# A change to a kernel

A Trainium2 kernel in raw Bass. Each change is traced through the code before it is run; then its result is given, and at the end why.

## The inputs

From the reference program:

~~~python
kernel_name = 'mk_hybrid_d1_jaxref_r8_8d0e67'
~~~

The reference program's inputs, by name, type and shape:

~~~text
L0_attn_a_x: float32 [1, 2048, 256]
L0_attn_a_Wq: float32 [256, 256]
L0_attn_a_Wk: float32 [64, 256]
L0_attn_a_Wv: float32 [64, 256]
L0_attn_a_Wo: float32 [256, 256]
L0_attn_a_bo: float32 [256]
L0_attn_a_q_norm_w: float32 [16]
L0_attn_a_k_norm_w: float32 [16]
L0_attn_b_Wa: float32 [256, 256]
L0_attn_b_Wx: float32 [256, 256]
L0_attn_b_ba: float32 [256]
L0_attn_b_bx: float32 [256]
L0_attn_b_Lam: float32 [256]
L0_ffn_gate_weight: float32 [64, 256]
L0_ffn_Wg: float32 [64, 176, 256]
L0_ffn_Wu: float32 [64, 176, 256]
L0_ffn_Wd: float32 [64, 256, 176]
L0_ffn_Sg: float32 [352, 256]
L0_ffn_Su: float32 [352, 256]
L0_ffn_Sd: float32 [256, 352]
~~~

## The kernel

This version passes the check below. Parts that the changes do not touch are left out, as marked.

~~~python
from contextlib import ExitStack
import numpy as np
import concourse.bass as bass
from concourse import mybir
F32 = mybir.dt.float32
BF16 = mybir.dt.bfloat16
U32 = mybir.dt.uint32
I32 = mybir.dt.int32
ALU = mybir.AluOpType
ACT = mybir.ActivationFunctionType
AX = mybir.AxisListType
P = 128
T, C = 2048, 256
NT = T // P
CT = 4
NC = NT // CT
CW = CT * P
CH = C // P
H, G, D = 16, 4, 16
HG = H // G
QK = H + G
NPART = 6
SOFT_CAP = 50.0
E, M, CAP, TOPK, NGRP, TOPG = 64, 176, 96, 6, 8, 3
MH = M // 2
MS = 352
# ... lines 27 to 32 stand in the diff
VCOL = C + E
NACC = 4
YROWS = NACC * T + E
NXP = 2
K0 = NC - 1
QR = 24
BIG, YBIG = 8192.0, 16384.0
GATES = (0, 2, 1, 3)
ZW = 688
VW = 32
LN_EPS, RMS_EPS = 1e-5, 1e-6
def constants():
    p = np.arange(P)
    ident = np.eye(P)
    before = (p[:, None] < p[None, :]) * 1.0
    neg = np.where(p[:, None] > p[None, :], -1e30, 0.0)
    wide = np.zeros((P, 2 * P))
    wide[:, P] = 1.0
    tail = np.where(p[:, None] > np.arange(NT)[None, :], np.exp(-SOFT_CAP), 0.0)
    tail[NT:] = 0.0
    e = np.arange(E)[None, :]
    base = np.broadcast_to(BIG - CAP * e, (P, E))
    lastv = YBIG - (NACC * T + p[:, None] - p[:, None] % NACC)
    ycode = YBIG - NACC * (P * np.arange(NT)[None, :] + p[:, None])
    ybase = np.broadcast_to(YBIG + np.arange(EH)[None, :] % NACC, (P, EH))
    tok = P * np.arange(NT)[None, :] + p[:, None] + 1.0
    parts = [ident, before, neg, wide, tail, base, lastv, ycode, ybase, tok]
    at, where = 0, {}
    for name, a in zip(("ident", "before", "neg", "wide", "tail", "base", "lastv", "ycode", "ybase", "tok"), parts):
        where[name] = (at, at + a.shape[1])
        at += a.shape[1]
# ... lines 64 to 70 left out
def hybrid_kernel(nc, x_d, wqkv_d, wo_d, bo_d, nw_d, gate_d, wgu_d, wd_d, sgu_d, sd_d, wab_d, bab_d,
                  const_d, cs_d, out_d, where):
    with ExitStack() as whole:
        def sem(name):
            return whole.enter_context(nc.semaphore(name))
        def keep(name, shape, dt=F32):
            return whole.enter_context(nc.sbuf_tensor(name, shape, dt))
        buf_d = [nc.dram_tensor(f"expert_in{f}", [E * CAP, RW], F32).ap() for f in range(2)]
        y_d = [nc.dram_tensor(f"expert_out{f}", [YROWS, C], F32).ap() for f in range(2)]
        buf_e = [b.rearrange("(e s) c -> s e c", s=CAP) for b in buf_d]
        xn_d = nc.dram_tensor("normed", [T, C], F32).ap()
        PS = whole.enter_context(nc.psum_tensor("PS", [P, 8, 512], F32))
        X = keep("X", [P, NT, C])
        xnT = keep("xnT", [P, CH, CW])
# ... lines 85 to 93 left out
        sd = keep("sd", [P, SC, C])
# ... lines 95 to 113 left out
        sth = keep("sth", [P, 2, CW])
        sact = keep("sact", [P, SC, CW])
        shared_space = keep("shared_space", [P, NT * QK * D])
        qk = shared_space[:].rearrange("p (t h d) -> p t h d", t=NT, h=QK)
        def routing_space(i, n):
            return shared_space[:, i * CT * E:(i + n) * CT * E].rearrange("p (r e) -> p r e", r=CT)
        ex, wsel, slot, nov, val = (routing_space(i, 1) for i in range(5))
        tw = routing_space(5, 2)
        sta = shared_space[:, 7 * CT * E:7 * CT * E + CW]
        def const(name):
            return consts[:, where[name][0]:where[name][1]]
        x_loaded = [sem(f"x_loaded{c}") for c in range(NC)]
        c_loaded, w_loaded, r_loaded, bo_loaded, wo_loaded, presets, zero_ready = map(
            sem, ("c_loaded", "w_loaded", "r_loaded", "bo_loaded", "wo_loaded", "presets", "zero_ready"))
        xna_ready, xnaT_psum, xnaT_ready, qkv_psum, qkv_copied, bias_added, sums_psum, vrep_ready = map(
            sem, ("xna_ready", "xnaT_psum", "xnaT_ready", "qkv_psum", "qkv_copied", "bias_added", "sums_psum", "vrep_ready"))
        early_exps, early_sel, early_tw, early_tanh = map(sem, ("early_exps", "early_sel", "early_tw", "early_tanh"))
        bab_loaded, wab_loaded = map(sem, ("bab_loaded", "wab_loaded"))
        tails_psum, tails_ready, parts_ready, spare_psum, spare_taken = map(
            sem, ("tails_psum", "tails_ready", "parts_ready", "spare_psum", "spare_taken"))
        scores_ready, tanh_done, exp_done, probs_used, av_copied = map(
            sem, ("scores_ready", "tanh_done", "exp_done", "probs_used", "av_copied"))
        cleared, weights2_loaded, out_stored = map(sem, ("cleared", "weights2_loaded", "out_stored"))
        rows_ready, rowsT_psum, rowsT_ready, logits_psum, shifted_ready, exps_ready = map(
            sem, ("rows_ready", "rowsT_psum", "rowsT_ready", "logits_psum", "shifted_ready", "exps_ready"))
        sel_ready, place_psum, placed, routed, tw_ready, tw_psum, last_taken, wov_copied = map(
            sem, ("sel_ready", "place_psum", "placed", "routed", "tw_ready", "tw_psum", "last_taken", "wov_copied"))
        shared_psum, shared_tanh, shared_act, shared_out, shared_added = map(
            sem, ("shared_psum", "shared_tanh", "shared_act", "shared_out", "shared_added"))
        dispatched = [sem(f"dispatched{i}") for i in range(NXP)]
# ... lines 144 to 149 stand in the diff
        y_sent = [sem(f"y_sent{i}") for i in range(EU)]
        y_ld = [sem(f"y_loaded{i}") for i in range(CT)]
        late_ld = [[sem(f"late_loaded{c}_{i}") for i in range(CT)] for c in range(NC)]
        late_psum, late_summed = map(sem, ("late_psum", "late_summed"))
        o95_loaded, sum_psum, combined = map(sem, ("o95_loaded", "sum_psum", "combined"))
        xr_ready, xrT_psum, xrT_ready, gates_psum, gates_tanh, decay_ready, square_ready = map(
            sem, ("xr_ready", "xrT_psum", "xrT_ready", "gates_psum", "gates_tanh", "decay_ready", "square_ready"))
        root_ready, input_ready, state_ready, state_psum, x3_ready, lam_abs, lam_exp = map(
            sem, ("root_ready", "input_ready", "state_ready", "state_psum", "x3_ready", "lam_abs", "lam_exp"))
        def bcast(ap, axis, shape):
            return ap.unsqueeze(axis).to_broadcast(shape)
        def row_statistics(dve, c):
            for r in range(CT):
                dve.bn_stats(st[:, r, :], X[:, c * CT + r, :])
            dve.drain()
            for r in range(CT):
                dve.bn_aggr(mv[:, r, :], st[:, r, :])
            dve.drain()
            dve.tensor_scalar(ve[:], mv[:, :, 1], LN_EPS, None, ALU.add)
            dve.drain()
            dve.tensor_scalar(rstd[:].bitcast(I32), ve[:].bitcast(I32), -0.5, float(0x5F3759DF), ALU.mult, ALU.add)
            dve.tensor_scalar(ve[:], ve[:], -0.5, None, ALU.mult)
            dve.drain()
            for _ in range(3):
                dve.tensor_tensor(nt[:], rstd[:], rstd[:], ALU.mult)
                dve.drain()
                dve.tensor_tensor(nt[:], nt[:], ve[:], ALU.mult)
                dve.drain()
                dve.scalar_tensor_tensor(rstd[:], nt[:], 1.5, rstd[:], ALU.add, ALU.mult)
# ... lines 179 to 185 left out
        def best_experts(dve):
            dve.tensor_reduce(gs[:, :, 0:NGRP], ex.rearrange("p r (g e) -> p r g e", g=NGRP), AX.X, ALU.max)
            dve.tensor_reduce(rsum[:], ex, AX.X, ALU.add)
# ... lines 189 to 219 left out
        def counted(dve, counts):
            dve.tensor_tensor(slot, counts[:, 0:CT * E].rearrange("p (r e) -> p r e", r=CT), bcast(run[:], 1, [P, CT, E]), ALU.add)
            dve.drain()
            return dve.tensor_tensor(run[:], run[:], counts[:, CT * E:(CT + 1) * E], ALU.add)
        def slot_values(dve, k):
            b, c = k % NXP, k % NC
            dve.scalar_tensor_tensor(nov, slot, CAP - 1.5, selb[:], ALU.is_lt, ALU.mult)
# ... lines 227 to 237 left out
        def destination_rows(dve, k):
            return dve.tensor_scalar(didx[k % NXP][:], v8[:, :, 0:TOPK], -1.0, BIG, ALU.mult, ALU.add)
# ... lines 240 to 243 left out
        def dispatch_rows(pool, k):
# ... lines 245 to 247 left out
            for r in range(CT):
                for j in range(TOPK):
                    pool.indirect_dma_start(
                        out=buf_d[f], out_offset=bass.IndirectOffsetOnAxis(ap=didx[b][:, r, j:j + 1], axis=0),
                        in_=xp[b][:, r, :], in_offset=None, bounds_check=E * CAP - 1, oob_is_err=False)\
                        .then_inc(dispatched[b], 16)
        def store_normed(sp, k):
            sp.wait_ge(rows_ready, k + 1)
            sp.dma_start(xn_d.rearrange("(i p) c -> p i c", p=P)[:, (k % NC) * CT:(k % NC + 1) * CT, :],
                         xp[k % NXP][:, :, 0:C]).then_inc(stored[k % NXP], 16)
        with ExitStack() as ctx:
# ... lines 259 to 278 left out
            QT = sb("QT", [NPART * D, QR, CW], BF16)
# ... lines 280 to 282 left out
            PR = sb("PR", [P, 3, HG, CW])
            av = sb("av", [P, 2, CW])
# ... lines 285 to 305 left out
            def _(sp):
# ... lines 307 to 324 left out
                for k in range(K0):
                    store_normed(sp, k)
                sp.wait_ge(cleared, 64)
            @block.gpsimd
            def _(pool):
# ... lines 330 to 334 left out
                for c in range(NC):
                    pool.wait_ge(xna_ready, c + 1)
                    xc = X[:, CT * c:CT * (c + 1), :]
                    pool.tensor_tensor(xc, xc, bo[:].unsqueeze(1).to_broadcast([P, CT, C]), ALU.add).then_inc(bias_added, 1)
# ... lines 339 to 342 left out
            def _(pe):
# ... lines 344 to 375 left out
                def turn_heads(c, a):
# ... lines 377 to 379 left out
                    for hh in range(2):
                        for r in range(CT):
                            last = pe.transpose(bank[0:NPART * D, hh * CW + r * P:hh * CW + (r + 1) * P],
                                                parts[:, r, 2 * a + hh, :, :].rearrange("p s d -> p (s d)"), identb[:])
# ... lines 384 to 452 left out
                def shared_down(k, i):
                    if i % 2 == 0:
                        down_bank[k] = spare_bank()
                        pe.wait_ge(spare_taken, gate_piece[k, SC - 1] + 1)
                    for m in range(SC):
                        w = SMS[m][1] - SMS[m][0]
                        last = pe.matmul(PS[:, down_bank[k], (i % 2) * C:(i % 2 + 1) * C], sact[0:w, m, i * P:(i + 1) * P],
                                         sd[0:w, m, :], start=(m == 0), stop=(m == SC - 1), skip_group_check=True)
                    if i % 2:
                        last.then_inc(spare_psum, 1)
                def route(k, u, at):
                    for h in range(CH):
                        if u == at["rows"] + h:
                            turn_rows(k, h)
                    if u == at["logits"]:
                        logits(k)
                    for m in range(SC):
                        for j in range(2):
                            if u == at["shared"][m] + j:
                                shared_in(k, m, j)
                    if u == at["place"]:
                        place(k)
                    if u == at["over"]:
                        turn_over(k)
                    for i in range(CT):
                        if u == at["down"] + i:
                            shared_down(k, i)
                def scores(c, g, s):
                    n = first_step(c, g) + s
                    lo, diagonal = cols(c, s), s >= CT * c
                    for pr in range(2):
                        if n:
                            pe.wait_ge(tanh_done, 2 * n + pr - 1)
                        for hh in range(2):
                            bank = S0 + 2 * pr + hh
                            last = pe.matmul(PS[:, bank, lo:CW], KT[:, g, s * P:(s + 1) * P],
                                             QT[:, (H * c + g * HG + 2 * pr + hh) % QR, lo:CW], start=True, stop=not diagonal, skip_group_check=True)
# ... lines 490 to 492 left out
                def values(c, g, s):
# ... lines 494 to 497 left out
                    for j in range(HG):
                        last = pe.matmul(PS[VW * j:VW * (j + 1), AV0 + unit % 2, cols(c, s):CW], V[:, g, s, :],
                                         PR[:, n % 3, j, cols(c, s):CW], start=(s == 0), stop=(s == CT * (c + 1) - 1),
# ... lines 501 to 566 left out
            def _(act):
                act.preload_act_table(ACT.Exp)
                act.wait_ge(presets, 2)
                for c in range(NC):
# ... lines 571 to 573 left out
                    act.activation(xnaT[c % 2][:], PS[:, 2 * (c % 2):2 * (c % 2) + 2, :], ACT.Copy).then_inc(xnaT_ready, 1)
                    for r in range(CT):
                        act.wait_ge(qkv_psum, CT * c + r + 1)
                        act.activation(qk[:, c * CT + r, :, :], PS[:, 4 + r, 0:QK * D].rearrange("p (h d) -> p h d", h=QK), ACT.Copy)
                        act.activation(V[:, :, c * CT + r, 0:D], PS[:, 4 + r, QK * D:(QK + G) * D].rearrange("p (g d) -> p g d", g=G),
                                       ACT.Copy).then_inc(qkv_copied, 1)
                def tanhs(c, g, s):
# ... lines 581 to 583 left out
                    for pr in range(2):
                        act.wait_ge(scores_ready, 2 * n + pr + 1)
                        act.activation(PR[:, n % 3, 2 * pr:2 * pr + 2, cols(c, s):CW], PS[:, S0 + 2 * pr:S0 + 2 * pr + 2, cols(c, s):CW], ACT.Tanh,
                                       scale=1.0 / (SOFT_CAP * D ** 0.5)).then_inc(tanh_done, 1)
                def exps(n, lo):
                    act.wait_ge(tanh_done, 2 * n + 2)
                    act.activation(PR[:, n % 3, :, lo:CW], PR[:, n % 3, :, lo:CW], ACT.Exp, scale=SOFT_CAP).then_inc(exp_done, 1)
# ... lines 591 to 593 left out
                def shared(k, m):
                    n = k * SC + m
                    w = SMS[m][1] - SMS[m][0]
                    act.wait_ge(spare_psum, gate_piece[k, m])
                    if n >= 2:
                        act.wait_ge(spare_taken, gate_piece[(n - 2) // SC, (n - 2) % SC])
                    act.activation(sth[0:w, n % 2, :], PS[0:w, BG0 + (gate_piece[k, m] - 1) % 2, :], ACT.Tanh, scale=0.5)\
                       .then_inc(early_tanh, 1)
                lo = None
                for c in range(NC):
                    for g in range(G):
                        for s in range(CT * (c + 1)):
# ... lines 606 to 610 left out
                            for k in range(K0):
                                if c == routed_in[k]:
                                    if u == route_at[k]["shared"][0]:
                                        row_exps(k)
                                    for m in range(SC):
# ... lines 616 to 619 left out
            def _(dve):
                hd = D // 2
                def statistics(t0, t1):
# ... lines 623 to 631 left out
                    dve.tensor_scalar(v, mva[:, t0:t1, 1], LN_EPS, None, ALU.add)
                    dve.drain()
                    roots(v, r, n)
                def roots(v, r, n):
                    dve.tensor_scalar(r.bitcast(I32), v.bitcast(I32), -0.5, float(0x5F3759DF), ALU.mult, ALU.add)
                    dve.drain()
                    for _ in range(3):
# ... lines 639 to 642 left out
                        dve.scalar_tensor_tensor(r, n, 1.5, r, ALU.add, ALU.mult)
# ... lines 644 to 652 left out
                def lengths(c):
# ... lines 654 to 657 left out
                    dve.tensor_reduce(ms[:], raf, AX.X, ALU.add)
# ... lines 659 to 662 left out
                    dve.tensor_scalar(ri[:], ri[:], D ** -0.5, RMS_EPS, ALU.mult, ALU.add)
# ... lines 664 to 666 left out
                def rotate(c):
# ... lines 668 to 678 left out
                    dve.tensor_tensor(raf, raf, rbf, ALU.add)
# ... lines 680 to 705 left out
                def take_heads(c, a):
                    bank = PS[0:NPART * D, spare_bank(), :].bitcast(BF16).rearrange("p (a n) -> p a n", a=2)
                    q = (H * c + 2 * a) % QR
                    dst = QT[:, q:q + 2, :] if a < H // 2 else KT[:, 2 * a - H:2 * a - H + 2, CW * c:CW * (c + 1)]
                    dve.tensor_copy(dst, bank).then_inc(spare_taken, 1)
                def take_sums(c, g):
# ... lines 712 to 715 left out
                    dve.tensor_tensor(av[:, g % 2, :].rearrange("p (r n) -> p r n", r=CT),
                                      PS[:, AV0 + unit % 2, :].rearrange("p (r n) -> p r n", r=CT),
                                      tails[:, g, CT * c:CT * (c + 1)].unsqueeze(2).to_broadcast([P, CT, P]), ALU.add).then_inc(av_copied, 1)
# ... lines 719 to 730 left out
                def add_output(c, r):
# ... lines 732 to 735 left out
                    dve.tensor_tensor(xt, xt, PS[:, bank, 0:C], ALU.add).then_inc(spare_taken, 1)
# ... lines 737 to 753 left out
                def shared(k, m):
                    w = SMS[m][1] - SMS[m][0]
                    bank = spare_bank()
                    dve.wait_ge(early_tanh, k * SC + m + 1)
                    dve.drain()
                    dve.scalar_tensor_tensor(sta[0:w, :], sth[0:w, (k * SC + m) % 2, :], 1.0, PS[0:w, bank, :], ALU.add, ALU.mult)\
# ... lines 760 to 780 left out
                def take_over(k):
                    bank = spare_bank()
                    dve.tensor_copy(WovT[:, CW * k:CW * (k + 1)], PS[0:E, bank, :])
# ... lines 784 to 787 left out
                def shared_add(k):
                    for i in range(2):
                        bank = spare_bank()
                        xc = X[:, CT * k + 2 * i:CT * k + 2 * i + 2, :].rearrange("p r n -> p (r n)")
                        dve.tensor_tensor(xc, xc, PS[:, bank, :], ALU.add).then_inc(spare_taken, 1)
# ... lines 793 to 802 left out
                dve.tensor_copy(tri[:], const("before"))
# ... lines 804 to 901 left out
                        take_rows(2)
                        divide(3, 1)
                        shift(2)
                        shared(2, 0)
                        choose(2)
                        destinations(2)
                        shared(2, 1)
                        shared(2, 2)
                        take_sums(3, 2)
                        divide(3, 2)
                        take_over(2)
                        shared_add(2)
                take_sums(NC - 1, G - 1)
                divide(NC - 1, G - 1)
                for h in range(CH):
                    take_output(NC - 1, h)
                for r in range(CT):
                    add_output(NC - 1, r)
        wab = keep("wab", [P, CH, 2 * C])
        bab = keep("bab", [P, 3, CH])
        WGU = keep("WGU", [P, EU, CH, 2 * M])
        WD_space = keep("WD_space", [P, EU * 2 * C])
        WD = WD_space[0:MH, :].rearrange("p (e m c) -> p e m c", e=EU, m=2)
        XE = keep("XE", [CAP, 2, EH, RW])
        XT = keep("XT", [P, 2, EH, CH, CAP])
        gth = keep("gth", [MH, 2, 2 * CAP])
        gta = keep("gta", [MH, 2 * CAP])
        ha = keep("ha", [MH, 2, 2, CAP])
# ... lines 930 to 947 stand in the diff
        block = whole.enter_context(nc.Block())
        @block.sync
# ... lines 950 to 960 stand in the diff
                    sp.wait_ge(xt_psum, n - 1)
                    sp.wait_ge(meta_ready, n - 1)
                sp.dma_start(XE[:, h % 2, :, :], buf_e[f][:, EH * h:EH * (h + 1), :]).then_inc(x_ld[h % 2], 16)
            def last_slots(f):
                sp.wait_ge(last_rows, 16 * (f + 1))
                sp.dma_start(buf_d[f].rearrange("(e s) c -> e s c", s=CAP)[:, CAP - 1, :], lrow[:]).then_inc(last_stored, 16)
            def experts(f):
                for b in range(NXP):
                    sp.wait_ge(dispatched[b], 16 * CT * TOPK * chunks_in(b, NC * (f + 1)))
# ... lines 970 to 976 stand in the diff
            def results(f, c):
                n = NC * f + c
                if c == 0:
                    for q in range(EU):
                        sp.wait_ge(y_sent[q], 16 * (E // EU) * (f + 1))
                    sp.dma_start(O95[:], y_d[f][NACC * T:YROWS, :]).then_inc(o95_loaded, 16)
                for r in range(CT):
                    if f == 0 and c:
                        sp.wait_ge(sum_psum, CT * (n - 1) + r + 1)
                    if f and c == 0:
                        sp.wait_ge(sum_psum, CT * (NC - 1) + r + 1)
                    if f and c == NC - 1:
                        sp.wait_ge(late_summed, 1)
                    i = CT * c + r
                    results_tile = late_results[c][:, r, :] if f else GB[:, r, :]
# ... lines 992 to 1009 stand in the diff
                results(1, c)
            for c in range(NC):
                sp.wait_ge(combined, NC + c + 1)
                sp.dma_start(x_rows[:, CT * c:CT * (c + 1), :], X[:, CT * c:CT * (c + 1), :]).then_inc(out_stored, 16)
            sp.wait_ge(out_stored, 16 * NC)
        @block.gpsimd
        def _(pool):
            pool.memset(lrow[:, C:C + E], 1.0)
            pool.memset(lrow[:, VCOL:RW], 0.0)
            pool.drain()
            pool.tensor_copy(lrow[:, VCOL:VCOL + 1], const("lastv")[0:E, :])
            pool.drain()
            def last_slot(f):
                for b in range(NXP):
                    pool.wait_ge(stored[b], 16 * chunks_in(b, NC * (f + 1)))
                pool.wait_ge(last_index, f + 1)
                if f:
                    pool.wait_ge(last_stored, 16 * f)
                pool.indirect_dma_start(out=lrow[:, 0:C], out_offset=None, in_=xn_d,
                                        in_offset=bass.IndirectOffsetOnAxis(ap=lidx[:], axis=0),
                                        bounds_check=T - 1, oob_is_err=False).then_inc(last_rows, 16)
            def send(f, e):
                i = f * E + e
                n, j = i // EH, i % EH
                if j == 0:
                    pool.wait_ge(meta_ready, n + 1)
                pool.wait_ge(out_copied, i + 1)
                if e >= NACC:
                    pool.wait_ge(y_sent[(i - NACC) % EU], 16 * ((i - NACC) // EU + 1))
                pool.indirect_dma_start(
                    out=y_d[f], out_offset=bass.IndirectOffsetOnAxis(ap=yidx[:, n % 4, j:j + 1], axis=0),
                    in_=ob[:, i % EU, :], in_offset=None, bounds_check=YROWS - 1, oob_is_err=False,
                    compute_op=ALU.add)\
                    .then_inc(y_sent[i % EU], 16)
# ... lines 1044 to 1052 left out
        def _(pe):
            def turn_rows(k):
                pe.wait_ge(rows_ready, k + 1)
                if k >= NC:
                    pe.wait_ge(xrT_ready, k - NC + 1)
                for h in range(CH):
                    for r in range(CT):
                        last = pe.transpose(PS[:, T0 + h, r * P:(r + 1) * P], xp[k % NXP][:, r, h * P:(h + 1) * P], const("ident"))
# ... lines 1061 to 1072 left out
            def shared_in(k, m):
                n = k - K0
                lo, hi = SMS[m]
                if m:
                    pe.wait_ge(shared_act, n * SC + m)
# ... lines 1078 to 1084 left out
            def shared_down(k):
                pe.wait_ge(shared_act, (k - K0 + 1) * SC)
                for r in range(CT):
                    for m in range(SC):
                        w = SMS[m][1] - SMS[m][0]
                        last = pe.matmul(PS[:, S0 + r // 2, (r % 2) * C:(r % 2 + 1) * C], sact[0:w, m, r * P:(r + 1) * P],
                                         sd[0:w, m, :], start=(m == 0), stop=(m == SC - 1), skip_group_check=True)
# ... lines 1092 to 1098 left out
                    for j in range(r + 1):
                        pe.matmul(PS[:, PL, r * E:(r + 1) * E], onesb[:] if j < r else tri[:], selb[:, j, :],
                                  start=(j == 0), stop=(j == r), skip_group_check=True)
                for j in range(CT):
                    last = pe.matmul(PS[:, PL, CT * E:(CT + 1) * E], onesb[:], selb[:, j, :], start=(j == 0), stop=(j == CT - 1),
                                     skip_group_check=True)
                last.then_inc(place_psum, 1)
            def turn_over(k):
                pe.wait_ge(tw_ready, k - K0 + 1)
                pe.wait_ge(shifted_ready, k - K0 + 1)
                for r in range(CT):
                    last = pe.transpose(PS[:, LG, r * P:(r + 1) * P], tw[:, r, :], const("ident"))
                last.then_inc(tw_psum, 1)
            def experts(f):
                pe.wait_ge(shared_added, NC * (f + 1) - K0)
                pe.wait_ge(placed, NC * (f + 1) - K0)
                pe.wait_ge(last_taken, NC * (f + 1) - K0)
                pe.wait_ge(wov_copied, NC * (f + 1) - K0)
                if f:
                    pe.wait_ge(x3_ready, NC)
                def turn(h):
                    n = f * NH + h
                    pe.wait_ge(x_ld[h % 2], 16 * (n // 2 + 1))
                    if n >= 2:
                        pe.wait_ge(xt_ready, n - 1)
                    for j in range(EH):
                        for hh in range(CH):
                            last = pe.transpose(PS[:, 2 * (h % 2) + j // 2, ((j % 2) * CH + hh) * CAP:((j % 2) * CH + hh + 1) * CAP],
                                                XE[:, h % 2, j, hh * P:(hh + 1) * P], const("ident")[0:CAP, 0:CAP])
# ... lines 1128 to 1140 stand in the diff
                    i = f * E + e
# ... lines 1142 to 1149 stand in the diff
                for e in range(E):
                    gate_up(e)
                    if e % EH == 1 and e // EH + 1 < NH:
                        turn(e // EH + 1)
                    if e:
                        down(e - 1)
                down(E - 1)
            def combine(f, c):
                n = NC * f + c
                if c:
                    if f:
                        pe.wait_ge(combined, n)
                    else:
                        pe.wait_ge(x3_ready, c)
                else:
                    pe.wait_ge(xt_ready, NH * (f + 1))
                    pe.wait_ge(o95_loaded, 16 * (f + 1))
                for r in range(CT):
                    acc = PS[:, A0 + r // 2, (r % 2) * C:(r % 2 + 1) * C]
                    pe.wait_ge(y_ld[r], 16 * (n + 1))
                    for j in range(NACC):
                        pe.matmul(acc, const("ident"), GB[:, r, j * C:(j + 1) * C], start=(j == 0), stop=False, skip_group_check=True)
                    pe.matmul(acc, WovT[:, (CT * c + r) * P:(CT * c + r + 1) * P], O95[:], start=False, stop=True,
                              skip_group_check=True).then_inc(sum_psum, 1)
            def combine_late(c):
                if c >= 2:
                    pe.wait_ge(combined, NC + c - 1)
                elif c == 0:
# ... lines 1178 to 1184 left out
            def gates(c):
# ... lines 1186 to 1190 left out
                for h in range(CH):
                    for r in range(CT):
                        last = pe.transpose(PS[:, T0 + h, r * P:(r + 1) * P], xr[:, r, h * P:(h + 1) * P], const("ident"))
                last.then_inc(xrT_psum, 1)
                pe.wait_ge(xrT_ready, c + 1)
                if c == 0:
                    pe.wait_ge(wab_loaded, 16)
                pe.wait_ge(combined, c + 1)
                for n, j in enumerate(GATES):
                    if n >= 2:
                        pe.wait_ge(gates_tanh, 4 * c + n - 1)
                    for h in range(CH):
                        last = pe.matmul(PS[:, A0 + n % 2, :], wab[:, h, P * j:P * (j + 1)], xrT[:, h, :],
                                         start=(h == 0), stop=(h == CH - 1))
                    last.then_inc(gates_psum, 1)
            def turn_state(c):
                pe.wait_ge(state_ready, c + 1)
                pe.wait_ge(gates_tanh, 4 * c + 4)
                for r in range(CT):
                    for h in range(CH):
                        last = pe.transpose(PS[:, A0 + r // 2, (r % 2) * C + h * P:(r % 2) * C + (h + 1) * P],
                                            qa_[:, h, r * P:(r + 1) * P], const("ident"))
# ... lines 1213 to 1245 left out
        def _(act):
            act.wait_ge(lam_abs, 1)
            act.activation(lam[:, 1, :], lam[:, 0, :], ACT.Exp, scale=-1.0).then_inc(lam_exp, 1)
            def turned_rows(k):
                n = k - K0
                act.wait_ge(rowsT_psum, n + 1)
                if n:
                    act.wait_ge(shared_psum, n * SC)
                act.activation(xnT[:], PS[:, T0:T0 + 2, :], ACT.Copy).then_inc(rowsT_ready, 1)
# ... lines 1255 to 1257 left out
            def shared(k, m):
                n = (k - K0) * SC + m
                w = SMS[m][1] - SMS[m][0]
                act.wait_ge(shared_psum, n + 1)
                if n >= 2:
                    act.wait_ge(shared_act, n - 1)
                act.activation(sth[0:w, n % 2, :], PS[0:w, S0, :], ACT.Tanh, scale=0.5).then_inc(shared_tanh, 1)
            def over_weights(k):
                f, c = k // NC, k % NC
                act.wait_ge(tw_psum, k - K0 + 1)
                if f:
                    act.wait_ge(sum_psum, CT * (c + 1))
                act.activation(WovT[:, CW * c:CW * (c + 1)], PS[0:E, LG, :], ACT.Copy).then_inc(wov_copied, 1)
            def experts(f):
                def turned(h):
                    n = f * NH + h
                    act.wait_ge(xt_psum, n + 1)
                    for i in range(2):
                        last = act.activation(XT[:, h % 2, 2 * i:2 * i + 2, :, :].rearrange("p a h s -> p (a h s)"),
                                              PS[:, 2 * (h % 2) + i, 0:4 * CAP], ACT.Copy)
                    last.then_inc(xt_ready, 1)
                def gate(e):
                    i = f * E + e
                    act.wait_ge(gu_psum, i + 1)
                    if i >= 2:
                        act.wait_ge(act_ready, i - 1)
                    act.activation(gth[:, e % 2, :], PS[0:MH, 4 + e % 2, 0:2 * CAP], ACT.Tanh, scale=0.5).then_inc(gate_tanh, 1)
                def out(e):
                    i = f * E + e
                    n, j = i // EH, i % EH
                    if j == 0:
                        act.wait_ge(meta_ready, n + 1)
                    if i >= EU:
                        act.wait_ge(y_sent[i % EU], 16 * (i // EU))
                    act.wait_ge(down_psum, i + 1)
                    act.activation(ob[:, i % EU, :], PS[0:CAP, 6 + e % 2, 0:C], ACT.Copy,
                                   scale=wslot[:, n % 4, j:j + 1]).then_inc(out_copied, 1)
                turned(0)
                for e in range(E):
                    gate(e)
                    if e % EH == 1 and e // EH + 1 < NH:
                        turned(e // EH + 1)
                    if e:
                        out(e - 1)
                out(E - 1)
            def gates(c):
                act.wait_ge(xrT_psum, c + 1)
# ... lines 1305 to 1311 stand in the diff
                    act.wait_ge(gates_psum, 4 * c + n + 1)
                    act.activation((ra_ if j < 2 else ia_)[:, j % 2, :], PS[:, A0 + n % 2, :], ACT.Tanh, scale=0.5,
                                   bias=lam[:, 4 + j // 2, j % 2:j % 2 + 1]).then_inc(gates_tanh, 1)
                act.wait_ge(gates_tanh, 4 * c + 4)
                for h in range(CH):
                    last = act.activation(ra_[:, h, :], ra_[:, h, :], ACT.Exp, scale=lam[:, 6, h:h + 1], bias=lam[:, 6, h:h + 1])
# ... lines 1318 to 1324 stand in the diff
            shared(K0, 1)
            over_weights(K0)
            shared(K0, 2)
            experts(0)
            for c in range(NC + 1):
                k = NC + c - 1
                if c:
                    turned_rows(k)
                    shared(k, 0)
                    scores(k)
                if c < NC:
                    gates(c)
                if c:
                    shared(k, 1)
                if c < NC:
                    roots(c)
                if c:
                    shared(k, 2)
                    over_weights(k)
            act.preload_act_table(ACT.Exp)
            experts(1)
        @block.vector
        def _(dve):
            dve.memset(hc[:], 0.0)
            dve.wait_ge(bab_loaded, 16)
            L = bab[:, 2, :]
            dve.scalar_tensor_tensor(lam[:, 0, :], L, -1.0, L, ALU.mult, ALU.max).then_inc(lam_abs, 1)
            dve.tensor_scalar(lam[:, 4, :], bab[:, 0, :], 0.5, None, ALU.mult)
            dve.tensor_scalar(lam[:, 5, :], bab[:, 1, :], 0.5, None, ALU.mult)
            def lambdas():
                dve.wait_ge(lam_exp, 1)
                chain = [lambda: dve.tensor_scalar(lam[:, 2, :], lam[:, 1, :], 2.0, None, ALU.add),
# ... lines 1357 to 1359 left out
                         lambda: dve.tensor_scalar(lam[:, 3, :], lam[:, 2, :], 1 / 17, 1 / 15, ALU.mult, ALU.add)]
# ... lines 1361 to 1363 left out
                for d in (13, 11, 9, 7, 5, 3, 1):
                    dve.tensor_tensor(lam[:, 3, :], lam[:, 3, :], lam[:, 2, :], ALU.mult)
                    dve.drain()
                    dve.tensor_scalar(lam[:, 3, :], lam[:, 3, :], 1.0 / d, None, ALU.add)
# ... lines 1368 to 1371 left out
                dve.tensor_tensor(lam[:, 1, :], lam[:, 1, :], lam[:, 2, :], ALU.add)
# ... lines 1373 to 1385 left out
            def shared(k, m):
                n = (k - K0) * SC + m
# ... lines 1388 to 1392 left out
                dve.scalar_tensor_tensor(sta[0:w, :], sth[0:w, n % 2, :], 1.0, PS[0:w, S0, :], ALU.add, ALU.mult)
                dve.drain()
                dve.scalar_tensor_tensor(sact[0:w, m, :], PS[0:w, S0 + 1, :], 0.5, sta[0:w, :], ALU.mult, ALU.mult)\
                   .then_inc(shared_act, 1)
            def shared_add(k):
# ... lines 1398 to 1400 left out
                dve.tensor_tensor(xc, xc, PS[:, S0:S0 + 2, :].rearrange("p b n -> p (b n)"), ALU.add).then_inc(shared_added, 1)
# ... lines 1402 to 1413 left out
            def destinations(k):
# ... lines 1415 to 1422 left out
                if n:
                    dve.wait_ge(tw_psum, n)
# ... lines 1425 to 1427 left out
            def last_tokens(k):
                dve.wait_ge(tw_psum, k - K0 + 1)
# ... lines 1430 to 1433 left out
                if k % NC == NC - 1:
                    dve.tensor_scalar(lidx[:], runlast[:, 0:1], -1.0, 0.0, ALU.add, ALU.max).then_inc(last_index, 1)
            def slot_meta(f, h):
# ... lines 1437 to 1439 left out
                if n >= 4:
                    for j in range(EH):
                        i = (n - 4) * EH + j
                        dve.wait_ge(y_sent[i % EU], 16 * (i // EU + 1))
                flat = XE[:, h % 2, :, :].rearrange("p j c -> p (j c)")
                w0 = C + EH * h
                dve.tensor_copy(wslot[:, s, :], flat[:, w0:w0 + (EH - 1) * (RW + 1) + 1:RW + 1])
                dve.tensor_tensor(yidx[:, s, :], const("ybase")[0:CAP, :], XE[:, h % 2, :, VCOL], ALU.subtract)\
                   .then_inc(meta_ready, 1)
            def experts(f):
                slot_meta(f, 0)
                for e in range(E):
                    i = f * E + e
                    if e % EH == 2 and e // EH + 1 < NH:
                        slot_meta(f, e // EH + 1)
                    dve.wait_ge(gate_tanh, i + 1)
                    if i >= 2:
                        dve.wait_ge(down_psum, i - 1)
                    bank = PS[0:MH, 4 + e % 2, :]
                    dve.scalar_tensor_tensor(gta[:], gth[:, e % 2, :], 1.0, bank[:, 0:2 * CAP], ALU.add, ALU.mult)
                    dve.drain()
                    dve.scalar_tensor_tensor(ha[:, e % 2, :, :].rearrange("p m s -> p (m s)"), bank[:, 2 * CAP:4 * CAP], 0.5,
                                             gta[:], ALU.mult, ALU.mult).then_inc(act_ready, 1)
                    dve.drain()
            def combine(f, c):
                dve.wait_ge(sum_psum, CT * (NC * f + c + 1))
                xc = X[:, CT * c:CT * (c + 1), :].rearrange("p r n -> p (r n)")
                dve.tensor_tensor(xc, xc, PS[:, A0:A0 + 2, :].rearrange("p b n -> p (b n)"), ALU.add).then_inc(combined, 1)
                dve.drain()
            def combine_late(c):
                rows = late_results[c]
                for r in range(CT):
                    dve.wait_ge(late_ld[c][r], 16)
                    tables = rows[:, r, :].rearrange("p (j q n) -> p j q n", j=NACC // 2, q=2)
                    dve.tensor_tensor(tables[:, :, 0, :], tables[:, :, 0, :], tables[:, :, 1, :], ALU.add)
                dve.drain()
                dve.tensor_tensor(rows[:, :, 0:C], rows[:, :, 0:C], rows[:, :, 2 * C:3 * C], ALU.add)
                dve.drain()
                xc = X[:, CT * c:CT * (c + 1), :]
                dve.tensor_tensor(xc, xc, rows[:, :, 0:C], ALU.add).then_inc(late_summed, 1)
                dve.drain()
                dve.wait_ge(late_psum, c + 1)
                xf = xc.rearrange("p r n -> p (r n)")
                dve.tensor_tensor(xf, xf, PS[:, 4 * (c % 2):4 * (c % 2) + 2, :].rearrange("p b n -> p (b n)"), ALU.add).then_inc(combined, 1)
            def recur_rows(c):
                row_statistics(dve, c)
                if c:
                    dve.wait_ge(xrT_psum, c)
                for r in range(CT):
                    last = normed(dve, c, r, xr[:, r, :])
                last.then_inc(xr_ready, 1)
            def recur_inputs(c):
# ... lines 1492 to 1504 stand in the diff
                last.then_inc(state_ready, 1)
                dve.drain()
                dve.tensor_copy(hc[:], qa_[:, :, CW - 1])
            def recur_add(c):
                dve.wait_ge(state_psum, c + 1)
                xc = X[:, CT * c:CT * (c + 1), :].rearrange("p r n -> p (r n)")
                dve.tensor_tensor(xc, xc, PS[:, A0:A0 + 2, :].rearrange("p b n -> p (b n)"), ALU.add).then_inc(x3_ready, 1)
                dve.drain()
            norm_rows(K0)
            lambdas()
            shift(K0)
            choose(K0)
            destinations(K0)
            shared(K0, 0)
            shared(K0, 1)
            last_tokens(K0)
            shared(K0, 2)
            shared_add(K0)
            experts(0)
            for c in range(NC + 1):
                k = NC + c - 1
                if c:
                    norm_rows(k)
                if c < NC:
                    combine(0, c)
                    recur_rows(c)
                if c:
                    shift(k)
# ... lines 1533 to 1551 left out
def kernel(**inputs):
    import concourse.bacc as bacc
    from concourse.bass_utils import run_bass_kernel_spmd as launch
    def arr(name):
        return np.asarray(inputs["L0_" + name])
# ... lines 1557 to 1560 left out
    laid = [
# ... lines 1562 to 1567 left out
        ("wgu", np.concatenate([Wg, Wu], 1).transpose(0, 2, 1).reshape(E, CH, P, 2 * M).transpose(0, 2, 1, 3)),
        ("wd", Wd.transpose(0, 2, 1).reshape(E, 2, MH, C).transpose(0, 2, 1, 3)),
        ("sgu", halves(np.concatenate([arr("ffn_Sg"), arr("ffn_Su")], 0))),
        ("sd", np.pad(arr("ffn_Sd").T, ((0, SC * P - MS), (0, 0))).reshape(SC, P, C).transpose(1, 0, 2)),
# ... lines 1572 to 1585 left out
~~~

## The check

Each version is built for the chip and then run in the instruction-level simulator with its race detector on. The run must end, and the outputs must be finite and agree with the reference within bounds. A version can fail by a data race, a semaphore race, a deadlock, NaN or inf, wrong values, a read of memory that it has not written, or a refusal by the build. The simulator fills memory that was never written with NaN and refuses most reads of bytes that still belong to an earlier tile.

## Change 1, to the kernel above

~~~diff
--- before.py
+++ after.py
@@ -27,6 +27,9 @@
 SMS = [(0, 128), (128, 256), (256, MS)]
 SC = len(SMS)
 EU = 8
+SPARE, SPARE2 = 10, 4
+EX = SPARE + SPARE2
+WF = CH * 2 * M + 2 * C
 EH = 4
 NH = E // EH
 RW = C + E + 4
@@ -144,6 +147,7 @@
         stored = [sem(f"stored{i}") for i in range(NXP)]
         last_index, last_rows, last_stored = map(sem, ("last_index", "last_rows", "last_stored"))
         w_ld = [sem(f"expert_weights{i}") for i in range(EU)]
+        first_ld = [sem(f"first_weights{x}") for x in range(EX)]
         x_ld = [sem(f"expert_inputs{i}") for i in range(2)]
         xt_psum, xt_ready, gu_psum, gate_tanh, act_ready, down_psum, out_copied, meta_ready = map(
             sem, ("xt_psum", "xt_ready", "gu_psum", "gate_tanh", "act_ready", "down_psum", "out_copied", "meta_ready"))
@@ -930,18 +934,28 @@
         ob = keep("ob", [CAP, EU, C])
         wslot = keep("wslot", [CAP, 4, EH])
         yidx = keep("yidx", [CAP, 4, EH], U32)
-        GB = keep("GB", [P, CT, NACC * C])
+        spare_space = keep("spare_space", [P, SPARE * WF])
+        def place_at(i, n):
+            return spare_space[:, i * CT * C:(i + n) * CT * C]
+        GB = place_at(0, NACC).rearrange("p (r n) -> p r n", r=CT)
+        xr = place_at(NACC, 1).rearrange("p (r c) -> p r c", r=CT)
+        xrT, ra_, ia_, qa_ = (place_at(NACC + i, 1).rearrange("p (h n) -> p h n", h=CH) for i in range(1, 5))
+        def first_weights(x):
+            space, at = (spare_space, x * WF) if x < SPARE else (shared_space, (x - SPARE) * WF)
+            return (space[:, at:at + CH * 2 * M].rearrange("p (h m) -> p h m", h=CH),
+                    space[0:MH, at + CH * 2 * M:at + WF].rearrange("p (m c) -> p m c", m=2))
+        def expert_weights(i):
+            f, e = i // E, i % E
+            if e < EX:
+                wgu, wd = first_weights(e)
+                return wgu, wd, first_ld[e], 32 * (f + 1)
+            j = f * (E - EX) + e - EX
+            return WGU[:, j % EU, :, :], WD[:, j % EU, :, :], w_ld[j % EU], 32 * (j // EU + 1)
         O95 = keep("O95", [E, C])
         result_width = CT * NACC * C
-        late_results = [GB[:], WGU[:].rearrange("p e h m -> p (e h m)")[:, 0:result_width].rearrange("p (r n) -> p r n", r=CT),
-                        WD_space[:, 0:result_width].rearrange("p (r n) -> p r n", r=CT), GB[:]]
-        xr = keep("xr", [P, CT, C])
-        xrT = keep("xrT", [P, CH, CW])
-        ra_ = keep("ra_", [P, CH, CW])
-        ia_ = keep("ia_", [P, CH, CW])
-        qa_ = keep("qa_", [P, CH, CW])
+        late_results = [GB, WGU[:].rearrange("p e h m -> p (e h m)")[:, 0:result_width].rearrange("p (r n) -> p r n", r=CT),
+                        WD_space[:, 0:result_width].rearrange("p (r n) -> p r n", r=CT), GB]
         hc = keep("hc", [P, CH])
-        filler = keep("filler", [P, 3584])
         lam = keep("lam", [P, 8, CH])
         T0, A0, LG, PL, S0 = 0, 2, 4, 5, 6
         x_rows = out_d.rearrange("(i p) c -> p i c", p=P)
@@ -950,11 +964,26 @@
         def _(sp):
             sp.dma_start(bab[:], bab_d).then_inc(bab_loaded, 16)
             def weights(i):
-                q, e = i % EU, i % E
-                if i >= EU:
-                    sp.wait_ge(down_psum, i - EU + 1)
-                sp.dma_start(WGU[:, q, :, :], wgu_d[e]).then_inc(w_ld[q], 16)
-                sp.dma_start(WD[:, q, :, :], wd_d[e]).then_inc(w_ld[q], 16)
+                wgu, wd, loaded, _ = expert_weights(i)
+                f, e = i // E, i % E
+                j = f * (E - EX) + e - EX
+                if e >= EX and j >= EU:
+                    before_f, before_e = (j - EU) // (E - EX), EX + (j - EU) % (E - EX)
+                    sp.wait_ge(down_psum, before_f * E + before_e + 1)
+                sp.dma_start(wgu, wgu_d[e]).then_inc(loaded, 16)
+                sp.dma_start(wd, wd_d[e]).then_inc(loaded, 16)
+            def first_spare(f):
+                if f:
+                    sp.wait_ge(x3_ready, NC)
+                    sp.wait_ge(sum_psum, CT * NC)
+                    sp.wait_ge(combined, NC)
+                for e in range(SPARE):
+                    weights(f * E + e)
+            def first_spare2(f):
+                sp.wait_ge(tw_psum, NC * (f + 1) - K0)
+                sp.wait_ge(shared_act, (NC * (f + 1) - K0) * SC)
+                for e in range(SPARE, EX):
+                    weights(f * E + e)
             def inputs(f, h):
                 n = f * NH + h
                 if n >= 2:
@@ -970,7 +999,9 @@
                 sp.wait_ge(last_stored, 16 * (f + 1))
                 for h in range(3):
                     inputs(f, h)
-                for e in range(EU, E):
+                for h in range(3, (EX + EU - 1) // EH + 1):
+                    inputs(f, h)
+                for e in range(EX + EU, E):
                     if e % EH == 1 and e // EH + 1 < NH:
                         inputs(f, e // EH + 1)
                     weights(f * E + e)
@@ -992,18 +1023,23 @@
                     sp.dma_start(results_tile, y_d[f][NACC * P * i:NACC * P * (i + 1), :].rearrange("(p k) c -> p (k c)", k=NACC))\
                       .then_inc(late_ld[c][r] if f else y_ld[r], 16)
             for q in range(EU):
-                weights(q)
+                weights(EX + q)
+            first_spare(0)
             sp.dma_start(wab[:], wab_d).then_inc(wab_loaded, 16)
             store_normed(sp, K0)
+            first_spare2(0)
             last_slots(0)
             experts(0)
             results(0, 0)
             for q in range(EU):
-                weights(E + q)
+                weights(E + EX + q)
             for c in range(1, NC):
                 results(0, c)
-            for c in range(NC):
+            for c in range(NC - 1):
                 store_normed(sp, NC + c)
+            first_spare(1)
+            store_normed(sp, NC + K0)
+            first_spare2(1)
             last_slots(1)
             experts(1)
             for c in range(NC):
@@ -1128,13 +1164,14 @@
                     last.then_inc(xt_psum, 1)
                 def gate_up(e):
                     i, h = f * E + e, e // EH
-                    pe.wait_ge(w_ld[e % EU], 32 * (i // EU + 1))
+                    wgu, _, loaded, count = expert_weights(i)
+                    pe.wait_ge(loaded, count)
                     pe.wait_ge(xt_ready, f * NH + h + 1)
                     if i >= 2:
                         pe.wait_ge(act_ready, i - 1)
                     for j in range(4):
                         for hh in range(CH):
-                            last = pe.matmul(PS[0:MH, 4 + e % 2, j * CAP:(j + 1) * CAP], WGU[:, e % EU, hh, MH * j:MH * (j + 1)],
+                            last = pe.matmul(PS[0:MH, 4 + e % 2, j * CAP:(j + 1) * CAP], wgu[:, hh, MH * j:MH * (j + 1)],
                                              XT[:, h % 2, e % EH, hh, :], start=(hh == 0), stop=(hh == CH - 1))
                     last.then_inc(gu_psum, 1)
                 def down(e):
@@ -1142,8 +1179,9 @@
                     pe.wait_ge(act_ready, i + 1)
                     if i >= 2:
                         pe.wait_ge(out_copied, i - 1)
+                    wd = expert_weights(i)[1]
                     for m in range(2):
-                        last = pe.matmul(PS[0:CAP, 6 + e % 2, 0:C], ha[:, e % 2, m, :], WD[:, e % EU, m, :],
+                        last = pe.matmul(PS[0:CAP, 6 + e % 2, 0:C], ha[:, e % 2, m, :], wd[:, m, :],
                                          start=(m == 0), stop=(m == 1))
                     last.then_inc(down_psum, 1)
                 turn(0)
@@ -1305,7 +1343,7 @@
                 if c:
                     act.wait_ge(input_ready, c)
                     act.wait_ge(gates_psum, 4 * c)
-                act.activation(xrT[:], PS[:, T0:T0 + 2, :], ACT.Copy).then_inc(xrT_ready, 1)
+                act.activation(xrT, PS[:, T0:T0 + 2, :], ACT.Copy).then_inc(xrT_ready, 1)
                 if c:
                     act.wait_ge(state_ready, c)
                 for n, j in enumerate(GATES):
@@ -1318,7 +1356,7 @@
                 last.then_inc(decay_ready, 1)
             def roots(c):
                 act.wait_ge(square_ready, c + 1)
-                act.activation(qa_[:], qa_[:], ACT.Sqrt, scale=-1.0, bias=1.0).then_inc(root_ready, 1)
+                act.activation(qa_, qa_, ACT.Sqrt, scale=-1.0, bias=1.0).then_inc(root_ready, 1)
             turned_rows(K0)
             scores(K0)
             shared(K0, 0)
@@ -1492,13 +1530,13 @@
                 dve.wait_ge(decay_ready, c + 1)
                 if c:
                     dve.wait_ge(state_psum, c)
-                dve.tensor_tensor(qa_[:], ra_[:], ra_[:], ALU.mult).then_inc(square_ready, 1)
+                dve.tensor_tensor(qa_, ra_, ra_, ALU.mult).then_inc(square_ready, 1)
                 dve.wait_ge(xrT_ready, c + 1)
-                dve.scalar_tensor_tensor(ia_[:], ia_[:], 1.0, xrT[:], ALU.add, ALU.mult).then_inc(input_ready, 1)
+                dve.scalar_tensor_tensor(ia_, ia_, 1.0, xrT, ALU.add, ALU.mult).then_inc(input_ready, 1)
             def recur_states(c):
                 dve.wait_ge(root_ready, c + 1)
                 dve.drain()
-                dve.scalar_tensor_tensor(ia_[:], qa_[:], 0.5, ia_[:], ALU.mult, ALU.mult)
+                dve.scalar_tensor_tensor(ia_, qa_, 0.5, ia_, ALU.mult, ALU.mult)
                 dve.drain()
                 for h in range(CH):
                     last = dve.tensor_tensor_scan(qa_[:, h, :], ra_[:, h, :], ia_[:, h, :], hc[:, h:h + 1], ALU.mult, ALU.add)
~~~

### Trace

1. Hunks in diff order.
   - Constants: SPARE=10, SPARE2=4, EX=14, WF=2·352+512=1216 floats.
   - Semaphores: 14 new `first_ld`.
   - Buffers: `GB`, `xr`, `xrT`, `ra_`, `ia_`, `qa_` become views of `spare_space` [P, 12160]; `filler` goes; `first_weights` and `expert_weights` map experts 0..9 to `spare_space`, 10..13 to `shared_space`, and 14..63 to the 8-slot ring `WGU`/`WD`.
   - SP: `weights` rewritten with ring index j; `first_spare` and `first_spare2` added.
   - SP `experts(f)`: input loads h=3.. hoisted, loop now from EX+EU.
   - SP top level: new order of weight loads and `store_normed`.
   - PE: `gate_up` and `down` take operands and counts from `expert_weights`.
   - ACT and DVE: `[:]` dropped from `xrT`, `qa_`, `ra_`, `ia_`.

2. Space. Removed: GB 4·1024=4096 floats, five tiles of 1024 make 5120, filler 3584, in all 12800. Added: 12160. SBUF shrinks by 640 floats per partition. The views need 9·1024=9216 ≤ 12160. In `shared_space`, 4·1216=4864 ≤ 16·20·16=5120. The printed semaphores come to roughly 143 with the new 14, below the 256 on the core, of which some are reserved. Fits.

3. View shapes. `place_at(0, NACC)` is 4096 wide, viewed r=4, n=1024, as `GB` was. `xrT` is 1024 wide as h=2, n=512. `wd` is `space[0:MH, ...]` with m=2, c=256, the same partitions (88) as the `ha` operand. All start at partition 0 of SBUF, so the matmul operands remain legal.

4. Do first-pass weights in `spare_space` meet `GB` or `xr` writes? Experts 0..7 cover floats 0..9727, which the views overlap. `results(0, 0)` waits for every `y_sent[q]` ≥ 16·8=128. Those follow `out_copied`, which follows `down_psum`, so PE has finished with the weights. `xr` is written in `recur_rows(0)` after `combine(0, 0)`, which waits `sum_psum` ≥ 4, later on PE than the last `down`. Closed.

5. Does `first_spare(1)` overwrite live recurrence data? It waits `x3_ready` ≥ 4, `sum_psum` ≥ 16 and `combined` ≥ 4. The fourth `x3_ready` comes from `recur_add(3)`, which waits `state_psum` ≥ 4. The `hc` copy from `qa_` sits earlier on the strict-FIFO VectorE with a `drain` after the add in between chunks, and `turn_state(3)` is what `state_psum` reports. `GB` was read by PE before that. Ordered by `sp.wait_ge(x3_ready, NC)`, whose increment sits on the VectorE add behind `dve.wait_ge(state_psum, c + 1)`.

6. Does `first_spare2` hit routing scratch? Experts 10 and 11 cover floats 0..2431 of `shared_space`; routing uses 0..2303. For f=0 the waits are `tw_psum` ≥ 1 and `shared_act` ≥ 3. DVE runs `last_tokens(K0)` before `shared(K0, 2)`, whose second operation makes the third `shared_act`, after `sta` was read. For f=1 the values are 5 and 15. The DVE order for the last chunk is in omitted lines, so that part is not decided here.

7. Ring arithmetic. First fills are `weights(14..21)`, j=0..7, no wait. `weights(22)`: j=8, `before_e`=14, waits `down_psum` ≥ 15, slot 0, whose reader was expert 14. Second pass: `weights(78)` has j=50, slot 2, predecessor j=42, which is expert 56, wait `down_psum` ≥ 57. PE's count for it is 32·(6+1)=224, and slot 2 has had j=2,10,18,26,34,42,50, seven loads of 32. Consistent, including across passes.

8. `first_ld[e]`: PE waits 32 for f=0 and 64 for f=1. Two DMAs of 16 each arrive per pass. The second pass is issued only after the first was consumed, so no full value mixes increments of two loads. Closed.

9. Is every `inputs(f, h)` for h=0..15 still issued exactly once? The first loop gives h=0,1,2. The new loop is `for h in range(3, (EX + EU - 1) // EH + 1)`. With EX+EU-1=21, 21//4=5, plus 1 is 6, so it gives h=3,4,5. The last loop is `for e in range(EX + EU, E)`, e=22..63, issuing `inputs(f, e // EH + 1)` when e%4 is 1. The first such e is 25, giving h=7; then 29 gives 8, and so on to 57, giving 15. In the earlier form e=21 gave h=21//4+1=6. That iteration is now outside the loop and the hoisted range stops before 6. So `inputs(0, 6)` is never issued.

10. What does PE do with it? `turn(6)` is called after `gate_up(21)`, as e%EH is 1 and e//EH+1 is 6. It executes `pe.wait_ge(x_ld[h % 2], 16 * (n // 2 + 1))`: n=6, `x_ld[0]` ≥ 64. Even loads issued by then are h=0,2,4, making 48. The only further one that could raise it is `inputs(0, 8)`, whose own guard is `sp.wait_ge(xt_psum, n - 1)`, that is 7, and the seventh `xt_psum` increment is the end of `turn(6)` itself.

11. How far does SP get? With PE stopped before `down(20)`, `down_psum` is 20. `weights(22..24)` wait 15, 16, 17 and pass. At e=25 `inputs(0, 7)` waits `xt_psum` ≥ 6, met by turns 0..5, and `meta_ready` ≥ 6, met by `slot_meta(0, 5)` which DVE reaches at e=18. It raises `x_ld[1]` only. `weights(25..27)` wait 18, 19, 20 and pass. `weights(28)`: j=14, `before_e`=20, waits `down_psum` ≥ 21. SP stops there. The cycle is closed: SP needs `down(20)`, which is behind `turn(6)` on the in-order PE queue.

12. Can another queue supply the missing 16? `x_ld` is incremented only in the `XE` load inside `inputs`; GpSimd's `send` increments `y_sent`, and the ACT and DVE code printed issues no `XE` load. The `experts(f)` loops of SP are printed in full through the diff. Nothing rescues it.

13. Do the earlier hoisted loads hang sooner? `inputs(0, 3..5)` wait `xt_psum` and `meta_ready` ≥ 2, 3, 4. Experts 0..21 have their weights by then, so PE advances and DVE reaches `slot_meta(0, 3)` at e=14. They pass, and no stop comes before `turn(6)`.

14. Weighing: the memory reuse is well ordered where printed, with one second-pass order undecided behind omitted lines. The skipped `inputs(0, 6)` is certain on every schedule and met in the first pass, before any second-pass hazard. The forecast is a deadlock: PE waiting for `x_ld[0]` ≥ 64 at 48, SP waiting for `down_psum` ≥ 21 at 20.

Verdict before the run: it deadlocks (chance of passing: 2 in 100).

### Result

The version deadlocked.

~~~text
DeadlockException: Deadlock detected!
simulate(): machine quiescent with 7 timeline(s) still parked — deadlock:
  Core 0: PE waits for SP, SP waits for PE.
  Core 0: PE is stuck at I-7557 (EventSemaphore, just before kernel.py:1162): expert_inputs0 (Sem186) is 48 and must be >= 64. SP I-5607 (DMACopy, kernel.py:992) would add 16, but comes 3 instructions after I-5603, where SP is stuck; 10 more instructions would add to it.
  Core 0: SP is stuck at I-5603 (DMACopy, kernel.py:973): down_psum (Sem193) is 20 and must be >= 21. PE I-7569 (Matmult, kernel.py:1184) would add 1, but comes 11 instructions after I-7557, where PE is stuck; 107 more instructions would add to it.
  Core 0: ACT is stuck at I-10111 (Activation, kernel.py:1314): xt_psum (Sem188) is 6 and must be >= 7. PE I-7565 (Matmult, kernel.py:1162) would add 1, but comes 8 instructions after I-7557, where PE is stuck; 25 more instructions would add to it.
  Core 0: DVE is stuck at I-11334 (EventSemaphore, just before kernel.py:1484): expert_inputs0 (Sem186) is 48 and must be >= 64. SP I-5607 (DMACopy, kernel.py:992) would add 16, but comes 3 instructions after I-5603, where SP is stuck; 10 more instructions would add to it.
  Core 0: PL is stuck at I-6244 (EventSemaphore, just before kernel.py:1075): out_copied (Sem194) is 20 and must be >= 21. ACT I-10116 (Activation, kernel.py:1331) would add 1, but comes 3 instructions after I-10111, where ACT is stuck; 107 more instructions would add to it.
~~~

## Trying a fix

Step 9 found it: `inputs(0, 6)` is never issued. So PE and DVE lack 16 on `expert_inputs0` (48, need 64), and SP waits for `down_psum` 21 at 20. The hoisted range must include h=6, ahead of `weights(22)`, as the earlier order had it.

~~~diff
--- before.py
+++ after.py
@@ -1000,5 +1000,5 @@
                 for h in range(3):
                     inputs(f, h)
-                for h in range(3, (EX + EU - 1) // EH + 1):
+                for h in range(3, (EX + EU - 1) // EH + 2):
                     inputs(f, h)
                 for e in range(EX + EU, E):
~~~

The hoisted loop now gives h=3..6 and the last loop 7..15, each once per pass. `inputs(0, 6)` waits for `xt_psum` and `meta_ready` of 5; `slot_meta(0, 4)` comes at e=18, whose weights are loaded, so no new cycle forms. The remaining risk is the second pass: `first_spare2(1)` may overwrite routing scratch whose last reader rests on omitted lines, though an order like the first pass is likely. Chance of passing: 86 in 100.

The patched version passed the check.

The run confirms the bound 7; nothing was run on a chip. The patch cures the fault, adds no order beyond the restored load, and gives up no part of the change. "`slot_meta(0, 4)` comes at e=18" is false: DVE calls it at e = 14. "Ahead of `weights(22)`" is stricter than needed: anywhere after `inputs(0, 5)` and before `weights(28)` would do. The forecast guessed at omitted second-pass lines.

## Why change 1 failed

The deciding rule comes from the code: every `XE` tile that PE waits for must be loaded once in each pass. Before the change the loop from e = 8 issued both inputs and weights, and its first input, at e = 9, was h = 3, right after `for h in range(3)`, so no input index fell between two loops. A chip would hang as well: the missing DMA instruction leaves an unsatisfiable semaphore wait, which the Trainium skill's "Debugging Trainium Hangs" lists among the causes of a hang.

The trace in hindsight. Step 9 decided it, and steps 10 and 11 led from it to the two waits that the run reported.

Step 10 is false in "The only further one that could raise it is `inputs(0, 8)`". That is only the next one: 4 even loads remain in the first pass and 7 in the second, 11 in all. Every one stands behind the SP stop.

Step 13 is false in "DVE reaches `slot_meta(0, 3)` at e=14". The code calls it at e = 10; e = 14 calls `slot_meta(0, 4)`.

Step 6 left the second-pass reuse of `shared_space` open behind omitted lines. The failing run stops in the first pass. The patched version keeps that order and passed the check, which clears it in the simulator only.

To carry over. When a load issued inside a weight loop is split into a hoisted range and a later start, list the tile indices from both loops and check that each one the consumer waits for appears exactly once, above all where the new start passes an iteration that used to issue one.
